# A change to a kernel

A Trainium2 kernel in raw Bass. Each change is traced through the code before it is run; then its result is given, and at the end why.

## The inputs

The reference program's inputs, by name, type and shape:

~~~text
x: float32 [64, 64, 256]
ctx_2048: float32 [64, 64, 256]
L0_attn_Wq: float32 [192, 256]
L0_attn_Wk: float32 [192, 256]
L0_attn_Wv: float32 [384, 256]
L0_attn_Wb: float32 [6, 256]
L0_attn_Wa: float32 [6, 256]
L0_attn_A_log: float32 [6]
L0_attn_dt_bias: float32 [6]
L0_attn_conv_wq: float32 [192, 4]
L0_attn_conv_wk: float32 [192, 4]
L0_attn_conv_wv: float32 [384, 4]
L0_attn_Wg: float32 [384, 256]
L0_attn_norm_w: float32 [64]
L0_attn_Wo: float32 [256, 384]
L0_xattn_w_in: float32 [192, 64]
L0_xattn_b_in: float32 [192]
L0_xattn_w_out: float32 [64, 64]
L0_xattn_b_out: float32 [64]
L0_xattn_w_ct: float32 [64, 64]
L0_xattn_b_ct: float32 [64]
L0_ffn_gate_weight: float32 [128, 256]
L0_ffn_gate_up_proj: float32 [48, 192, 256]
L0_ffn_down_proj: float32 [48, 256, 96]
L0_ffn_old_to_new: int32 [128]
~~~

## The kernel

This version passes the check below. Parts that the changes do not touch are left out, as marked.

~~~python
from contextlib import ExitStack
import numpy as np
import concourse.bass as bass
from concourse import mybir
F32 = mybir.dt.float32
BF16 = mybir.dt.bfloat16
I32 = mybir.dt.int32
ALU = mybir.AluOpType
ACT = mybir.ActivationFunctionType
AX = mybir.AxisListType
P = 128
TOKENS, HID = 4096, 256
TILES = TOKENS // P
T = 64
# ... lines 15 to 22 left out
def after(eng, sem, n):
    if not isinstance(n, int) or n > 0:
        eng.wait_ge(sem, n)
def delta_rule(nc, X, dram, sems):
    with ExitStack() as ctx:
        def sb(name, shape, dt=F32):
            return ctx.enter_context(nc.sbuf_tensor(name, shape, dt))
        def bank(name):
            return ctx.enter_context(nc.psum_tensor(name, [P, 512], F32))
        def sem(name):
            sems.append(nc.alloc_semaphore(name))
            return sems[-1]
        ident = sb("a_ident", [P, P])
# ... lines 36 to 49 left out
        st = sb("a_st", [P, 6])
        mv = sb("a_mv", [P, 2])
        lv = sb("a_lv", [P, 1])
        rstd = sb("a_rstd", [P, 1])
# ... lines 54 to 107 left out
        stats = sem("a_stats")
        rstd_s = sem("a_rstd")
# ... lines 110 to 186 left out
        def run_tiles(eng, both):
            with eng.Fori(0, TILES // 2 - 1) as t:
                both(2 * t, 0, True, True)
                both(2 * t + 1, 1, True, True)
            both(TILES - 2, 0, True, False)
            both(TILES - 1, 1, False, False)
# ... lines 193 to 381 left out
        def _(act):
            act.wait_ge(loaded, 16 * N_LOADS)
            nc.scalar.activation(ea[:, :], alog[:, :], ACT.Exp).then_inc(decay_e, 1)
            def A(i, p=0):
                def norm_rstd():
                    act.wait_ge(stats, 2 * (i + 1))
                    after(act, xn_s, i)
                    nc.scalar.activation(lv[:, :], mv[:, 1:2], ACT.Ln, bias=eps_ln[:, :]).then_inc(rstd_s, 1)
                    act.wait_ge(rstd_s, 2 * i + 1)
                    nc.scalar.activation(rstd[:, :], lv[:, :], ACT.Exp, scale=-0.5).then_inc(rstd_s, 1)
                def x_copy():
                    act.wait_ge(xt_mm, i + 1)
                    after(act, gate_mm, i)
                    nc.scalar.copy(xT[:, :, :].rearrange("p c t -> p (c t)"), a0[:, 0:HID]).then_inc(xt_s, 1)
# ... lines 396 to 402 left out
                def gate_tanh():
                    act.wait_ge(gate_mm, i + 1)
                    after(act, spl, 3 * i)
                    nc.scalar.activation(tg[:, :], a0[:, 0:VD + HEADS], ACT.Tanh, scale=0.5).then_inc(gate_th, 1)
                def conv_tanh():
                    act.wait_ge(conv, 4 * NCH * (i + 1))
                    after(act, silu_s, i)
                    nc.scalar.activation(th[:, :], y[:, :, :, :].rearrange("p c b t -> p (c b t)"), ACT.Tanh,
                                         scale=0.5).then_inc(tanh_s, 1)
# ... lines 412 to 416 left out
                def softplus():
                    act.wait_ge(spl, 3 * i + 2)
                    nc.scalar.activation(ez[:, :], az[:, :], ACT.Exp, scale=-1.0).then_inc(ez_s, 1)
                    act.wait_ge(ez_s, 2 * i + 1)
                    nc.scalar.activation(lz[:, :], ez[:, :], ACT.Ln, bias=1.0).then_inc(ez_s, 1)
                def inv_norms():
                    act.wait_ge(ss_mm, i + 1)
                    after(act, qk_s, i)
                    nc.scalar.activation(rl[:, :], a1[:, :], ACT.Ln, bias=eps_l2[:, :]).then_inc(rs_s, 1)
                    act.wait_ge(rs_s, 2 * i + 1)
                    nc.scalar.activation(rs[:, :], rl[:, :], ACT.Exp, scale=-0.5).then_inc(rs_s, 1)
                def v_copy():
# ... lines 429 to 431 left out
                    nc.scalar.copy(V[p][:, :], a1[:, 0:VD]).then_inc(v_s, 1)
                def decay():
                    for f in range(2):
                        act.wait_ge(d_mm[f], i + 1)
                        after(act, Eb_s[f], i)
                        nc.scalar.activation(E[:, f, :, :].rearrange("p h t -> p (h t)"), (a0, a1)[f][:, 0:H3],
                                             ACT.Exp).then_inc(E_s[f], 1)
                return (norm_rstd, x_copy), z_copy, gate_tanh, conv_tanh, softplus, squares, inv_norms, v_copy, decay
            def B(i, p):
# ... lines 441 to 463 left out
                def pv_copy():
                    for f in range(2):
                        act.wait_ge(Pv_mm[f], i + 1)
                        nc.scalar.copy(Pv[:, f, 0:3, :], diag(bA, f)[:, :, 0:DV]).then_inc(Pv_s[f], 1)
# ... lines 468 to 472 left out
                def o_rms():
                    act.wait_ge(oss_s, i + 1)
                    nc.scalar.activation(orl[:, :, :], oss[:, :, :], ACT.Ln, scale=1.0 / DV,
                                         bias=eps_rms[:, :]).then_inc(orr_s, 1)
                    act.wait_ge(orr_s, 2 * i + 1)
                    after(act, o1_s[1], i)
                    nc.scalar.activation(orr[:, :, :], orl[:, :, :], ACT.Exp, scale=-0.5).then_inc(orr_s, 1)
                def o_copy():
                    act.wait_ge(oT_mm, i + 1)
                    nc.scalar.copy(oT[:, :], bA[0][:, 0:VD]).then_inc(oT_s, 1)
# ... lines 483 to 533 left out
        def _(dve):
# ... lines 535 to 543 left out
            nc.vector.tensor_scalar(nega[:, :], ea[:, :], -1.0, None, ALU.mult).then_inc(decay_c, 1)
            nc.vector.tensor_scalar(nwh[:, :], nwh[:, :], 0.5, None, ALU.mult).then_inc(zeroed, 1)
            dve.wait_ge(zeroed, 8)
            dve.wait_ge(decay_c, 1)
            def A(i, p=0):
                xi = X[:, i, :] if isinstance(i, int) else X[:, bass.ds(i, 1), :].rearrange("p n d -> p (n d)")
                def norm():
                    after(dve, rstd_s, 2 * i)
                    nc.vector.bn_stats(st[:, :], xi).then_inc(stats, 1)
                    dve.wait_ge(stats, 2 * i + 1)
                    dve.sem_inc(held, 1)
                    nc.vector.bn_aggr(mv[:, :], st[:, :]).then_inc(stats, 1)
                def normalise():
                    dve.wait_ge(rstd_s, 2 * (i + 1))
                    after(dve, xt_mm, i)
                    nc.vector.tensor_scalar(xn[:, :], xi, mv[:, 0:1], rstd[:, 0:1], ALU.subtract, ALU.mult
                                            ).then_inc(xn_s, 1)
                def convolve(j, part):
# ... lines 562 to 565 left out
                    for c in range(4) if part == 0 else range(4, NCH):
                        if j == 0:
                            nc.vector.tensor_scalar(y[:, c, :, :], zp[:, c, :, 3:3 + T], cw[:, c, 3:4], None,
                                                    ALU.mult).then_inc(conv, 1)
                        else:
                            dve.wait_ge(conv, 4 * NCH * i + (j - 1) * NCH + c + 1)
                            nc.vector.scalar_tensor_tensor(out=y[:, c, :, :], in0=zp[:, c, :, 3 - j:3 - j + T],
                                                           scalar=cw[:, c, 3 - j:4 - j], in1=y[:, c, :, :],
                                                           op0=ALU.mult, op1=ALU.add).then_inc(conv, 1)
                def gates():
                    dve.wait_ge(gate_th, i + 1)
                    after(dve, gw_s, i)
                    nc.vector.scalar_tensor_tensor(out=gs[:, :], in0=tg[:, 0:VD], scalar=1.0, in1=a0[:, 0:VD],
                                                   op0=ALU.add, op1=ALU.mult).then_inc(gs_s, 1)
# ... lines 580 to 586 left out
                    nc.vector.scalar_tensor_tensor(out=az[:, :], in0=zz[:, :], scalar=-1.0, in1=zz[:, :],
                                                   op0=ALU.mult, op1=ALU.max).then_inc(spl, 1)
                def softplus():
# ... lines 590 to 593 left out
                    nc.vector.tensor_tensor(g[p][:, :], sp_[:, :], nega[:, :], ALU.mult).then_inc(g_s, 1)
                def silus():
# ... lines 596 to 598 left out
                    nc.vector.scalar_tensor_tensor(out=sy[:, :], in0=th[:, :], scalar=1.0,
                                                   in1=y[:, :, :, :].rearrange("p c b t -> p (c b t)"),
                                                   op0=ALU.add, op1=ALU.mult).then_inc(silu_s, 1)
                def norm_qk():
# ... lines 603 to 606 left out
                    nc.vector.tensor_tensor(qk[p][:, :, :].rearrange("p c t -> p (c t)"), sy[:, 0:QKC * P], rs[:, :],
                                            ALU.mult).then_inc(qk_s, 1)
                def k_heads():
# ... lines 610 to 613 left out
                    for h in range(HEADS):
                        nc.vector.tensor_scalar(kM[:, h, :], qk[p][:, 2 + h // 3, :], hmask[:, h % 3:h % 3 + 1], None,
                                                ALU.mult).then_inc(kM_s, 1)
                return (norm, normalise), convolve, gates, softplus, silus, norm_qk, k_heads
            def B(i, p):
                xi = X[:, i, :] if isinstance(i, int) else X[:, bass.ds(i, 1), :].rearrange("p n d -> p (n d)")
                def weigh():
                    for f in range(2):
                        dve.wait_ge(kk_mm[f], i + 1)
                        dve.wait_ge(EA_s[f], i + 1)
                        after(dve, LM_s[f], (LEVELS - 1) * i)
                        nc.vector.tensor_tensor(LT[:, f, :, :].rearrange("p h t -> p (h t)"), bA[f][:, 0:H3],
                                                EA[:, f, :, :].rearrange("p h t -> p (h t)"), ALU.mult
                                                ).then_inc(LT_s[f], 1)
                        dve.wait_ge(LT_s[f], i + 1)
                        after(dve, XU_mm[f], NL * i)
                        after(dve, U_mm[f], i)
                        nc.vector.tensor_tensor(LM[:, 0, f, :, :], LT[:, f, :, :],
                                                level[:, 0:1, :].to_broadcast([P, 3, P]), ALU.mult
                                                ).then_inc(L0_s[f], 1)
                        dve.wait_ge(L0_s[f], i + 1)
                        nc.vector.tensor_tensor(Xi[:, f, :, :], ident3, LM[:, 0, f, :, :], ALU.subtract
                                                ).then_inc(X1_s[f], 1)
                    for f in range(2):
                        dve.wait_ge(qk_mm[f], i + 1)
                        after(dve, O_mm[f], i)
                        nc.vector.tensor_tensor(AT[:, f, :, :].rearrange("p h t -> p (h t)"), bB[f][:, 0:H3],
                                                EA[:, f, :, :].rearrange("p h t -> p (h t)"), ALU.mult
                                                ).then_inc(AT_s[f], 1)
# ... lines 643 to 679 left out
                def o_norm():
                    for f in range(2):
# ... lines 682 to 684 left out
                        m = nc.vector.tensor_tensor(o1[:, f, :, :],
                                                    bP[f][:, 0:H3].rearrange("p (h d) -> p h d", d=P)[:, :, 0:DV],
                                                    orr[:, f, :].unsqueeze(2).to_broadcast([P, 3, DV]), ALU.mult)
# ... lines 688 to 692 left out
                    nc.vector.tensor_tensor(o2[:, :], o1[:, :, :, :].rearrange("p f h d -> p (f h d)"), gw[p][:, :],
                                            ALU.mult).then_inc(o2_s, 1)
                def add():
                    dve.wait_ge(out_mm, i + 1)
                    nc.vector.tensor_tensor(xi, xi, bB[0][:, 0:HID], ALU.add).then_inc(x_s, 1)
                return weigh, level_u, u_sub, o_sums, o_norm, add
            (norm, normalise), convolve, gates, softplus, silus, norm_qk, k_heads = A(0)
            norm()
            normalise()
# ... lines 702 to 711 left out
            def both(i, p, ahead, further):
                weigh, level_u, u_sub, o_sums, o_norm, add = B(i, p)
                if ahead:
                    _, convolve, gates, softplus, silus, norm_qk, k_heads = A(i + 1, 1 - p)
                weigh()
# ... lines 717 to 741 left out
            run_tiles(dve, both)
        @block.gpsimd
        def _(pool):
            pool.wait_ge(loaded, 16 * N_LOADS)
            pool.wait_ge(zeroed, 8)
            def gate_weight(i, p):
                pool.wait_ge(gs_s, i + 1)
                after(pool, o2_s, i - 1)
                nc.gpsimd.tensor_tensor(gw[p][:, :], gs[:, :], nwh[:, :], ALU.mult).then_inc(gw_s, 1)
            def decays(i, p):
                pool.wait_ge(g_s, i + 1)
                for f in range(2):
                    after(pool, d_mm[f], i)
                    nc.gpsimd.tensor_tensor(rD[:, f, :, :], upto[:, :].unsqueeze(1).to_broadcast([P, 3, P]),
                                            g[p][:, 3 * f:3 * f + 3].unsqueeze(2).to_broadcast([P, 3, P]), ALU.mult
                                            ).then_inc(rD_s[f], 1)
            def weights(i, p):
                for f in range(2):
                    pool.wait_ge(E_s[f], i + 1)
                    after(pool, EA_s[f], i)
                    nc.gpsimd.tensor_tensor(Eb[:, f, :, :], E[:, f, :, :],
                                            beta[p][:, 3 * f:3 * f + 3].unsqueeze(2).to_broadcast([P, 3, P]),
                                            ALU.mult).then_inc(Eb_s[f], 1)
# ... lines 765 to 767 left out
                    nc.gpsimd.tensor_tensor(EA[:, f, :, :], Eb[:, f, :, :],
                                            upto[:, :].unsqueeze(1).to_broadcast([P, 3, P]), ALU.mult
                                            ).then_inc(EA_s[f], 1)
            def levels(i, p):
                for l in range(1, LEVELS):
                    for f in range(2):
                        pool.wait_ge(LT_s[f], i + 1)
                        after(pool, Pv_mm[f], i)
                        nc.gpsimd.tensor_tensor(LM[:, l, f, :, :], LT[:, f, :, :],
                                                level[:, l:l + 1, :].to_broadcast([P, 3, P]), ALU.mult
# ... lines 778 to 787 left out
            run_tiles(pool, both)
# ... lines 789 to 802 left out
def banded_attention(nc, X, dram, sems):
    with ExitStack() as ctx:
        def sb(name, shape, dt=F32):
            return ctx.enter_context(nc.sbuf_tensor(name, shape, dt))
        def bank(name, dt=F32):
            return ctx.enter_context(nc.psum_tensor(name, [P, 2048 // (4 if dt == F32 else 2)], dt))
        def sem(name):
            sems.append(nc.alloc_semaphore(name))
            return sems[-1]
        UNITS = 2 * TILES
# ... lines 813 to 819 left out
        identb = sb("b_identb", [P, P], BF16)
# ... lines 821 to 832 left out
        ctxs = [sb(f"b_ctx{p}", [P, HID]) for p in range(2)]
        eps = sb("b_eps", [P, 1])
        st = sb("b_st", [P, 6])
        mv = sb("b_mv", [P, 2])
        lv = sb("b_lv", [P, 1])
        rstd = sb("b_rstd", [P, 1])
        xn = sb("b_xn", [P, HID])
# ... lines 840 to 856 left out
        yr = sb("b_yr", [P, HID])
        yy = sb("b_yy", [P, HID])
# ... lines 859 to 871 left out
        stats = sem("b_stats")
        rstd_s = sem("b_rstd")
# ... lines 874 to 903 left out
        def run_slots(slot):
            for k in range(4):
                slot(0, k)
            with slot.engine.Fori(1, UNITS // 4 - 1) as t:
# ... lines 908 to 915 left out
        def has_tile(t, k, ahead):
            return not isinstance(t, int) or 2 * t + k // 2 + ahead < TILES
        @block.sync
        def _(sp):
# ... lines 920 to 926 left out
            def stack(i, p, half):
# ... lines 928 to 932 left out
                sp.wait_ge(put[p], 16 * (half + 1))
# ... lines 934 to 941 left out
            def load_ctx(i, p):
                rows = dram["ctx"][i] if isinstance(i, int) else \
                    dram["ctx"][bass.ds(i, 1)].rearrange("n p d -> (n p) d")
# ... lines 945 to 968 left out
        def _(pe):
# ... lines 970 to 986 left out
            def maximum(u, b, p, n):
# ... lines 988 to 990 left out
                nc.tensor.matmul(o[:, 0:2 * SPAN].rearrange("p (h k) -> p h k", h=2), identb[:, :],
# ... lines 992 to 999 left out
            def turn_max(u):
                pe.wait_ge(np_s, 5 * (u + 1))
                after(pe, mt_s, u)
                for c in range(2):
                    m = nc.tensor.transpose(m2h[0:3 * NH, c * P:(c + 1) * P],
                                            NPt[:, c, :, :].rearrange("p j h -> p (j h)"), identb[:, :])
                m.then_inc(mt_mm, 1)
            def score(u, b, p, n):
# ... lines 1008 to 1010 left out
                nc.tensor.matmul(o[:, 0:2 * SPAN].rearrange("p (h k) -> p h k", h=2), identb[:, :],
# ... lines 1012 to 1019 left out
            def weigh(u, b, p, n):
                hp, kt = n // 2, n % 2
                pe.wait_ge(exp_s, SUB * u + n + 1)
                if n == 0:
                    after(pe, o_s, u)
                for h in range(2):
                    g = 2 * hp + h
                    r, c = 32 * (g % 4), (g // 4) * KEYS + kt * T
                    m = nc.tensor.matmul(bO[r:r + 32, c:c + SPAN], VA[p][:, kt, b * NH + g, :],
                                         PT[n % 4][:, h, :], start=(kt == 0), stop=(kt == 1),
                                         skip_group_check=True, tile_position=(0, r))
                m.then_inc(pv_mm, 1)
# ... lines 1032 to 1043 left out
            def slot(t, k):
                u, i, b, p = 4 * t + k, 2 * t + k // 2, k % 2, k // 2
                first = is_first(t, k)
                for n in range(SUB + 2):
# ... lines 1048 to 1050 left out
                    if n == 2 and not first:
                        if b == 0:
                            pe.wait_ge(r0_s, 2 * (i + 2) if has_tile(t, k, 1) else 2 * TILES)
# ... lines 1054 to 1062 left out
                    if n == 7 and not first:
                        if b == 0:
                            pe.wait_ge(v_s, i + 2 if has_tile(t, k, 1) else TILES)
# ... lines 1066 to 1080 left out
                    if n >= 2:
                        weigh(u, b, p, n - 2)
# ... lines 1083 to 1097 left out
            combine(TILES - 1)
        @block.scalar
        def _(act):
# ... lines 1101 to 1103 left out
            def norm(i):
                act.wait_ge(stats, 2 * (i + 1))
                nc.scalar.activation(lv[:, :], mv[:, 1:2], ACT.Ln, bias=eps[:, :]).then_inc(rstd_s, 1)
                act.wait_ge(rstd_s, 2 * i + 1)
                nc.scalar.activation(rstd[:, :], lv[:, :], ACT.Exp, scale=-0.5).then_inc(rstd_s, 1)
            def part(i, j):
                src, ready = ((r0, r0_s), (r1, r1_s), (r2, r2_s))[j]
                act.wait_ge(ready, (2 if j == 0 else 1) * (i + 1))
                nc.scalar.copy(parts[:, :, j, :], src[:, :].rearrange("p (w t) -> p w t", w=2)).then_inc(part_s[j], 1)
            def exps(u, n):
                act.wait_ge(s_mm, SUB * u + n + 1)
                after(act, pv_mm, SUB * u + n - 3)
                nc.scalar.activation(PT[n % 4][:, :, :].rearrange("p h t -> p (h t)"), bS[n % 2][:, 0:2 * SPAN],
                                     ACT.Exp).then_inc(exp_s, 1)
            def inverse_sums(u):
                act.wait_ge(den_mm, u + 1)
                after(act, on_s, u)
                nc.scalar.activation(lD[:, :], m0[:, :], ACT.Ln).then_inc(ln_s, 1)
                act.wait_ge(ln_s, 2 * u + 1)
                nc.scalar.activation(rDn[:, :], lD[:, :], ACT.Exp, scale=-1.0).then_inc(ln_s, 1)
            def relu(u, b, i):
                act.wait_ge(out_mm, u + 1)
                after(act, y_s, i)
                nc.scalar.activation(yr[b * T:(b + 1) * T, :], m1[b * T:(b + 1) * T, 0:KEYS], ACT.Relu,
                                     bias=bo[b * T:(b + 1) * T, :]).then_inc(relu_s, 1)
            def turned(u):
                act.wait_ge(mt_mm, u + 1)
                nc.scalar.copy(MT[:, :], m2h[0:3 * NH, 0:KEYS]).then_inc(mt_s, 1)
            def slot(t, k):
                u, i, b, p = 4 * t + k, 2 * t + k // 2, k % 2, k // 2
                first = is_first(t, k)
                for n in range(SUB):
                    if n == 7 and not first:
                        relu(u - 1, 1 - b, i - 1 if b == 0 else i)
                    exps(u, n)
# ... lines 1139 to 1148 left out
                if b == 0 and has_tile(t, k, 2):
                    norm(i + 2)
                if b == 1 and has_tile(t, k, 2):
                    part(i + 2, 1)
            norm(0)
            for j in range(3):
                part(0, j)
            norm(1)
# ... lines 1157 to 1163 left out
            relu(UNITS - 1, 1, TILES - 1)
        @block.vector
        def _(dve):
# ... lines 1167 to 1171 left out
            nc.vector.memset(eps[:, :], LN_EPS).then_inc(zeroed, 1)
            dve.wait_ge(loaded, 16 * 13)
            nc.vector.tensor_copy(identb[:, :], ident32[:, :]).then_inc(zeroed, 1)
            nc.vector.tensor_copy(band[:, :, :], band32[:, :, :]).then_inc(zeroed, 1)
            dve.wait_ge(zeroed, ZEROED)
            def tile_of(i):
                return X[:, i, :] if isinstance(i, int) else X[:, bass.ds(i, 1), :].rearrange("p n d -> p (n d)")
            def norm(i):
                nc.vector.bn_stats(st[:, :], tile_of(i)).then_inc(stats, 1)
                dve.wait_ge(stats, 2 * i + 1)
                dve.sem_inc(held, 1)
                nc.vector.bn_aggr(mv[:, :], st[:, :]).then_inc(stats, 1)
            def normalise(i):
                dve.wait_ge(rstd_s, 2 * (i + 1))
                after(dve, v_mm, i)
                nc.vector.tensor_scalar(xn[:, :], tile_of(i), mv[:, 0:1], rstd[:, 0:1], ALU.subtract, ALU.mult
                                        ).then_inc(xn_s, 1)
            def take_qk(i):
# ... lines 1190 to 1192 left out
                nc.vector.tensor_scalar(r0[:, 0:KEYS], m0[:, 0:KEYS], bq[:, 0:1], float(D8) ** -0.5,
                                        ALU.add, ALU.mult).then_inc(r0_s, 1)
# ... lines 1195 to 1215 left out
            def divide(u):
                dve.wait_ge(ln_s, 2 * (u + 1))
                after(dve, out_mm, u)
                nc.vector.tensor_tensor(On[:, :], Os[:, :], rDn[:, :], ALU.mult).then_inc(on_s, 1)
            def add(i):
                dve.wait_ge(ct_mm, i + 1)
                nc.vector.scalar_tensor_tensor(out=tile_of(i), in0=m2[:, 0:KEYS], scalar=bct[:, 0:1], in1=tile_of(i),
                                               op0=ALU.add, op1=ALU.add).then_inc(x_s, 1)
            def slot(t, k):
# ... lines 1225 to 1238 left out
                if b == 0 and has_tile(t, k, 2):
                    norm(i + 2)
# ... lines 1241 to 1243 left out
                if b == 0 and has_tile(t, k, 2):
                    normalise(i + 2)
            norm(0)
            normalise(0)
            take_qk(0)
            take_v(0, 0)
            norm(1)
            normalise(1)
# ... lines 1252 to 1257 left out
            add(TILES - 1)
        @block.gpsimd
        def _(pool):
# ... lines 1261 to 1263 left out
            def rest(i, j):
# ... lines 1265 to 1286 left out
            def times_ctx(i, p, half):
                pool.wait_ge(relu_s, 2 * (i + 1))
                pool.wait_ge(ctx_ld[p], 16 * (half + 1))
                after(pool, ct_mm, i)
                nc.gpsimd.tensor_tensor(yy[:, :], yr[:, :], ctxs[p][:, :], ALU.mult).then_inc(y_s, 1)
            def slot(t, k):
# ... lines 1293 to 1295 left out
                if b == 1 and has_tile(t, k, 2):
                    rest(i + 2, 0)
                    rest(i + 2, 1)
                if b == 0 and (not isinstance(t, int) or i >= 1):
                    times_ctx(i - 1, 1 - p, t - 1 + p)
            rest(0, 0)
            rest(0, 1)
            split_max(0)
            rest(1, 0)
            rest(1, 1)
            slot.engine = pool
            run_slots(slot)
            times_ctx(TILES - 1, 1, TILES // 2 - 1)
def attention_constants():
# ... lines 1310 to 1312 left out
    for half in range(2):
        query, key = half * P + r, half * 64 + c
        masks.append(np.where(np.abs(query - key) <= 64, 0.0, -1e30))
# ... lines 1316 to 1321 left out
def experts(nc, X, dram, sems, out):
    with ExitStack() as ctx:
        def sb(name, shape, dt=F32):
            return ctx.enter_context(nc.sbuf_tensor(name, shape, dt))
        def bank(name, dt=F32):
            return ctx.enter_context(nc.psum_tensor(name, [P, 512], dt))
        def sem(name):
            sems.append(nc.alloc_semaphore(name))
            return sems[-1]
        OLD, NEW, TOPK, CAP, INTER = 128, 48, 8, 96, 96
        ROW = HID + NEW
        HALF = TOKENS // 2
# ... lines 1334 to 1339 stand in the diff
        ramp = sb("e_ramp", [P, HALF])
        slotno = sb("e_slotno", [NEW, CAP])
        o2n = sb("e_o2n", [P, 1], I32)
        o2nf = sb("e_o2nf", [P, 1])
        perm = sb("e_perm", [P, NEW])
        gate = sb("e_gate", [P, HID])
# ... lines 1346 to 1366 stand in the diff
        first2 = sb("e_first2", [NEW, CAP])
        none = sb("e_none", [NEW, CAP])
        idf = sb("e_idf", [NEW, CAP])
        index = sb("e_index", [CAP, NEW], I32)
        gi = [sb(f"e_gi{k}", [CAP, 1], I32) for k in range(RING)]
        si = [sb(f"e_si{k}", [CAP, 1], I32) for k in range(2)]
        G = [sb(f"e_G{k}", [CAP, ROW]) for k in range(RING)]
        wgu = [sb(f"e_wgu{k}", [P, 2, 2 * INTER]) for k in range(RING)]
        wdn = [sb(f"e_wdn{k}", [INTER, HID]) for k in range(RING)]
# ... lines 1376 to 1378 left out
        Y = [sb(f"e_Y{p}", [CAP, HID]) for p in range(2)]
        bT = [bank(f"e_bT{p}") for p in range(2)]
        bL = [bank(f"e_bL{p}") for p in range(2)]
        bC = [bank(f"e_bC{p}") for p in range(2)]
        bD = [bank(f"e_bD{p}") for p in range(2)]
        rows = nc.dram_tensor("e_rows", [TOKENS + CAP, ROW], F32, kind="Internal").ap()
        acc = nc.dram_tensor("e_acc", [TOKENS + CAP, HID], F32, kind="Internal").ap()
# ... lines 1386 to 1390 left out
        stats = sem("e_stats")
        rstd_s = sem("e_rstd")
        h_s = sem("e_h")
        hT_mm = sem("e_hT_mm")
        hT_s = sem("e_hT")
        l_mm = sem("e_l_mm")
        lg_s = sem("e_lg")
        top_s = sem("e_top")
        rest_s = sem("e_rest")
        chosen_s = sem("e_chosen")
        ntop_s = sem("e_ntop")
        ex_s = sem("e_ex")
        em_s = sem("e_em")
        ei_s = sem("e_ei")
# ... lines 1405 to 1411 stand in the diff
        pick2 = sem("e_pick2")
        idf_s = sem("e_idf")
        id_mm = sem("e_id_mm")
        id_s = sem("e_id")
        gi_s = sem("e_gi")
        si_s = sem("e_si")
        fetched = [sem(f"e_fetched{k}") for k in range(RING)]
        w_ld = [sem(f"e_w_ld{k}") for k in range(RING)]
# ... lines 1420 to 1429 left out
        def tile_of(i):
            return X[:, i, :] if isinstance(i, int) else X[:, bass.ds(i, 1), :].rearrange("p n d -> p (n d)")
        @block.sync
        def _(sp):
            for dst, src in ((ident, "c_ident"), (names, "c_names"), (ramp, "c_ramp"), (slotno, "c_slotno"),
                             (gate, "w_gate"), (o2n, "old_to_new")):
                sp.dma_start(dst[:, :], dram[src]).then_inc(loaded, 16)
            for part in range(2):
                n = TILES // 2
# ... lines 1439 to 1442 left out
            sp.dma_start(acc[TOKENS:TOKENS + CAP, :], zrow[:, 0:HID]).then_inc(pad_out, 16)
            def load_weights(e, k):
                src_gu = dram["w_gu"][e] if isinstance(e, int) else \
                    dram["w_gu"][bass.ds(e, 1)].rearrange("n p c m -> (n p) c m")
                src_dn = dram["w_dn"][e] if isinstance(e, int) else \
                    dram["w_dn"][bass.ds(e, 1)].rearrange("n p m -> (n p) m")
                after(sp, dn_mm, e - RING + 1)
                sp.sem_inc(held, 1)
                sp.dma_start(wgu[k][:, :, :], src_gu).then_inc(w_ld[k], 16)
                sp.dma_start(wdn[k][:, :], src_dn).then_inc(w_ld[k], 16)
# ... lines 1453 to 1463 stand in the diff
                    load_weights(RING * t + k, k)
            sp.wait_ge(added, 16 * NEW)
            sp.dma_start(out, acc[0:TOKENS, :]).then_inc(final, 16)
# ... lines 1467 to 1486 stand in the diff
            pe.wait_ge(consts, 5)
            for c in range(2):
                m = nc.tensor.matmul(bT[0][:, c * NEW:(c + 1) * NEW], gate[:, c * P:(c + 1) * P], perm[:, :],
# ... lines 1490 to 1527 stand in the diff
            def expert(e, k, t):
                p = k % 2
                pe.wait_ge(fetched[k], 16 * (t + 1))
                after(pe, gt_s, e - 1)
                for c in range(2):
                    m = nc.tensor.transpose(bT[p][:, c * CAP:(c + 1) * CAP], G[k][:, c * P:(c + 1) * P],
                                            ident[0:CAP, 0:CAP])
                m.then_inc(gt_mm, 1)
            def expert_up(e, k, t):
# ... lines 1537 to 1540 left out
                for s in range(2):
                    for c in range(2):
                        m = nc.tensor.matmul(bL[p][0:INTER, s * CAP:(s + 1) * CAP],
# ... lines 1544 to 1546 left out
            def expert_down(e, k):
# ... lines 1548 to 1550 left out
                nc.tensor.matmul(bD[p][0:CAP, 0:HID], act_[p][:, :], wdn[k][:, :], start=True, stop=True
# ... lines 1552 to 1557 left out
                    expert_down(e, k)
            experts_of(0)
            with pe.Fori(1, NEW // RING) as t:
                experts_of(t)
        @block.scalar
        def _(act):
            nc.scalar.preload_act_table_set("natural_log_exp_and_others")
            act.wait_ge(loaded, 16 * 6)
# ... lines 1566 to 1584 stand in the diff
                after(act, gu_mm, e - 1)
                nc.scalar.copy(GT[p][:, :, :].rearrange("p c t -> p (c t)"), bT[p][:, 0:2 * CAP]).then_inc(gt_s, 1)
            def silu(e, k):
                p = k % 2
                act.wait_ge(gu_mm, e + 1)
                after(act, act_s, e - 1)
                nc.scalar.activation(sg[p][:, :], bL[p][0:INTER, 0:CAP], ACT.Silu).then_inc(sg_s, 1)
            def experts_of(t):
# ... lines 1593 to 1596 left out
            with act.Fori(1, NEW // RING) as t:
                experts_of(t)
        @block.vector
        def _(dve):
            nc.vector.memset(eps[:, :], LN_EPS).then_inc(consts, 1)
            nc.vector.memset(queue[:, :], 0.0).then_inc(consts, 1)
            nc.vector.memset(zrow[:, :], 0.0).then_inc(consts, 1)
            dve.wait_ge(loaded, 16 * 6)
            nc.vector.tensor_copy(identb[:, :], ident[:, :]).then_inc(consts, 1)
            nc.vector.tensor_copy(o2nf[:, :], o2n[:, :]).then_inc(pick, 1)
# ... lines 1607 to 1671 stand in the diff
                    dve.wait_ge(queue_s, TILES)
                nc.vector.max(first1[0:112, r * TOPK:(r + 1) * TOPK], queue[0:112, :]).then_inc(pick, 1)
                dve.wait_ge(pick, 2 + 2 * r)
                nc.vector.match_replace(out=queue[0:112, :], in_to_replace=first1[0:112, r * TOPK:(r + 1) * TOPK],
                                        in_values=queue[0:112, :], imm_value=-1.0).then_inc(pick, 1)
            dve.wait_ge(pick, 1 + 2 * ROUNDS)
            nc.vector.tensor_scalar(none[:, :], first1[0:NEW, :], 0.0, float(HALF), ALU.is_gt, ALU.mult
                                    ).then_inc(pick2, 1)
            nc.vector.tensor_copy(both2[:, CAP:2 * CAP], first1[64:64 + NEW, :]).then_inc(pick2, 1)
            dve.wait_ge(pick2, 2)
            nc.vector.tensor_tensor(both2[:, 0:CAP], first1[0:NEW, :], none[:, :], ALU.add).then_inc(pick2, 1)
            for r in range(ROUNDS):
                dve.wait_ge(pick2, 3 + 2 * r)
                nc.vector.max(first2[:, r * TOPK:(r + 1) * TOPK], both2[:, :]).then_inc(pick2, 1)
                dve.wait_ge(pick2, 4 + 2 * r)
                nc.vector.match_replace(out=both2[:, :], in_to_replace=first2[:, r * TOPK:(r + 1) * TOPK],
                                        in_values=both2[:, :], imm_value=-1.0).then_inc(pick2, 1)
# ... lines 1689 to 1691 left out
            nc.vector.tensor_tensor(none[:, :], none[:, :], slotno[:, :], ALU.mult).then_inc(idf_s, 1)
# ... lines 1693 to 1696 left out
            nc.vector.tensor_copy(index[:, :], bT[0][0:CAP, 0:NEW]).then_inc(id_s, 1)
            def gated(e, k):
# ... lines 1699 to 1701 left out
                nc.vector.tensor_tensor(act_[p][:, :], sg[p][:, :], bL[p][0:INTER, CAP:2 * CAP], ALU.mult
                                        ).then_inc(act_s, 1)
            def weighted(e, k):
# ... lines 1705 to 1707 left out
                nc.vector.tensor_scalar(Y[p][:, :], bD[p][0:CAP, 0:HID], G[k][:, bass.ds(e + HID, 1)], None,
                                        ALU.mult).then_inc(y_s, 1)
            def experts_of(t):
                for k in range(RING):
                    gated(RING * t + k, k)
                    weighted(RING * t + k, k)
            experts_of(0)
            with dve.Fori(1, NEW // RING) as t:
                experts_of(t)
# ... lines 1717 to 1724 stand in the diff
                after(pool, y_s, e - RING + 1)
                pool.sem_inc(held, 1)
                nc.gpsimd.tensor_copy(gi[k][:, :], index[:, bass.ds(e, 1)]).then_inc(gi_s, 1)
                pool.wait_ge(gi_s, e + 1)
                pool.sem_inc(held, 1)
                nc.gpsimd.indirect_dma_start(G[k][:, :], None, rows, bass.IndirectOffsetOnAxis(ap=gi[k][:, :], axis=0)
                                             ).then_inc(fetched[k], 16)
            def scatter(e, p):
                after(pool, added, 16 * e)
                pool.sem_inc(held, 1)
                nc.gpsimd.tensor_copy(si[p][:, :], index[:, bass.ds(e, 1)]).then_inc(si_s, 1)
# ... lines 1736 to 1738 left out
                nc.gpsimd.indirect_dma_start(acc, bass.IndirectOffsetOnAxis(ap=si[p][:, :], axis=0), Y[p][:, :], None,
# ... lines 1740 to 1745 left out
            with pool.Fori(1, NEW // RING - 1) as t:
# ... lines 1747 to 1749 left out
            for k in range(RING):
                e = NEW - RING + k
                if e + RING - 1 < NEW:
# ... lines 1753 to 1761 left out
def build(nc, dram, out):
    with nc.sbuf_tensor("x_residual", [P, TILES, HID], F32) as X:
# ... lines 1764 to 1768 left out
def laid_out(v):
# ... lines 1770 to 1791 left out
    return {
        "x": np.ascontiguousarray(v["x"].reshape(TOKENS, HID)),
        "w_qkv": np.ascontiguousarray(chunks(v["L0_attn_Wq"], v["L0_attn_Wk"], v["L0_attn_Wv"])
                                      .reshape(NCH * P, HID).T),
# ... lines 1796 to 1801 left out
        "ctx": np.ascontiguousarray(v["ctx_2048"].reshape(TILES, P, HID)),
# ... lines 1803 to 1816 left out
def kernel(**inputs):
# ... lines 1818 to 1826 left out
    out = nc.dram_tensor("out_dram", (TOKENS, HID), F32, kind="ExternalOutput").ap()
# ... lines 1828 to 1830 left out
~~~

## The check

Each version is built for the chip and then run in the instruction-level simulator with its race detector on. The run must end, and the outputs must be finite and agree with the reference within bounds. A version can fail by a data race, a semaphore race, a deadlock, NaN or inf, wrong values, a read of memory that it has not written, or a refusal by the build. The simulator fills memory that was never written with NaN and refuses most reads of bytes that still belong to an earlier tile.

## Change 1, to the kernel above

~~~diff
--- before.py
+++ after.py
@@ -1334,6 +1334,7 @@
         HT = TILES // 2
         ROUNDS = CAP // TOPK
         RING = 4
+        BUFS = 4
         ident = sb("e_ident", [P, P])
         identb = sb("e_identb", [P, P], BF16)
         names = sb("e_names", [P, NEW])
@@ -1346,21 +1347,21 @@
         gT = sb("e_gT", [P, 2, NEW])
         eps = sb("e_eps", [P, 1])
         zrow = sb("e_zrow", [CAP, ROW])
-        st = [sb(f"e_st{p}", [P, 6]) for p in range(2)]
-        mv = [sb(f"e_mv{p}", [P, 2]) for p in range(2)]
-        lv = [sb(f"e_lv{p}", [P, 1]) for p in range(2)]
-        rstd = [sb(f"e_rstd{p}", [P, 1]) for p in range(2)]
-        hw = [sb(f"e_hw{p}", [P, ROW]) for p in range(2)]
+        st = [sb(f"e_st{p}", [P, 6]) for p in range(BUFS)]
+        mv = [sb(f"e_mv{p}", [P, 2]) for p in range(BUFS)]
+        lv = [sb(f"e_lv{p}", [P, 1]) for p in range(BUFS)]
+        rstd = [sb(f"e_rstd{p}", [P, 1]) for p in range(BUFS)]
+        hw = [sb(f"e_hw{p}", [P, ROW]) for p in range(BUFS)]
         hT = [sb(f"e_hT{p}", [P, 2, P]) for p in range(2)]
-        lg = [sb(f"e_lg{p}", [P, NEW]) for p in range(2)]
-        top = [sb(f"e_top{p}", [P, TOPK]) for p in range(2)]
-        rest = [sb(f"e_rest{p}", [P, NEW]) for p in range(2)]
-        chosen = [sb(f"e_chosen{p}", [P, NEW], BF16) for p in range(2)]
-        ntop = [sb(f"e_ntop{p}", [P, 1]) for p in range(2)]
-        ex = [sb(f"e_ex{p}", [P, NEW]) for p in range(2)]
-        em = [sb(f"e_em{p}", [P, NEW]) for p in range(2)]
-        es = [sb(f"e_es{p}", [P, 1]) for p in range(2)]
-        ei = [sb(f"e_ei{p}", [P, 1]) for p in range(2)]
+        lg = [sb(f"e_lg{p}", [P, NEW]) for p in range(BUFS)]
+        top = [sb(f"e_top{p}", [P, TOPK]) for p in range(BUFS)]
+        rest = [sb(f"e_rest{p}", [P, NEW]) for p in range(BUFS)]
+        chosen = [sb(f"e_chosen{p}", [P, NEW], BF16) for p in range(BUFS)]
+        ntop = [sb(f"e_ntop{p}", [P, 1]) for p in range(BUFS)]
+        ex = [sb(f"e_ex{p}", [P, NEW]) for p in range(BUFS)]
+        em = [sb(f"e_em{p}", [P, NEW]) for p in range(BUFS)]
+        es = [sb(f"e_es{p}", [P, 1]) for p in range(BUFS)]
+        ei = [sb(f"e_ei{p}", [P, 1]) for p in range(BUFS)]
         queue = sb("e_queue", [P, HALF])
         first1 = sb("e_first1", [P, CAP])
         both2 = sb("e_both2", [NEW, 2 * CAP])
@@ -1405,7 +1406,7 @@
         w_s = sem("e_w")
         c_mm = sem("e_c_mm")
         queue_s = sem("e_queue")
-        rows_out = [sem(f"e_rows_out{p}") for p in range(2)]
+        rows_out = [sem(f"e_rows_out{p}") for p in range(BUFS)]
         acc_out = sem("e_acc_out")
         pad_out = sem("e_pad_out")
         pick = sem("e_pick")
@@ -1453,11 +1454,11 @@
             for e in range(RING):
                 load_weights(e, e)
             rows_t = rows[0:TOKENS, :].rearrange("(n p) d -> n p d", p=P)
-            with sp.Fori(0, TILES // 2) as t:
-                for p in range(2):
-                    sp.wait_ge(w_s, 2 * t + p + 1)
+            with sp.Fori(0, TILES // BUFS) as t:
+                for p in range(BUFS):
+                    sp.wait_ge(w_s, BUFS * t + p + 1)
                     sp.sem_inc(held, 1)
-                    sp.dma_start(rows_t[bass.ds(2 * t + p, 1)].rearrange("n p d -> (n p) d"), hw[p][:, :]
+                    sp.dma_start(rows_t[bass.ds(BUFS * t + p, 1)].rearrange("n p d -> (n p) d"), hw[p][:, :]
                                  ).then_inc(rows_out[p], 16)
             with sp.Fori(1, NEW // RING) as t:
                 for k in range(RING):
@@ -1467,20 +1468,18 @@
             sp.wait_ge(final, 16)
             sp.wait_ge(pad_out, 32)
             sp.wait_ge(acc_out, 32)
-            for p in range(2):
-                sp.wait_ge(rows_out[p], 16 * HT)
-        def run_tiles(eng, stage_a, stage_b):
-            stage_a(0, 0)
-            for i in range(2):
-                stage_a(i + 1, (i + 1) % 2)
-                stage_b(i, i % 2)
-            with eng.Fori(1, TILES // 2 - 1) as t:
-                for p in range(2):
-                    stage_a(2 * t + p + 1, 1 - p)
-                    stage_b(2 * t + p, p)
-            stage_a(TILES - 1, 1)
-            stage_b(TILES - 2, 0)
-            stage_b(TILES - 1, 1)
+            for p in range(BUFS):
+                sp.wait_ge(rows_out[p], 16 * (TILES // BUFS))
+        def run_tiles(eng, step):
+            quads = HT // BUFS
+            for p in range(BUFS):
+                step(0, p, 0, TILES)
+            for half in range(2):
+                with eng.Fori(1 - half, quads - half) as t:
+                    for p in range(BUFS):
+                        step(t, p, half, TILES)
+            for p in range(BUFS):
+                step(quads - 1, p, 1, BUFS - 1 - p)
         @block.tensor
         def _(pe):
             pe.wait_ge(loaded, 16 * 6)
@@ -1490,38 +1489,34 @@
                                      start=True, stop=True)
             m.then_inc(gT_mm, 1)
             pe.wait_ge(gT_s, 1)
-            def turn(i, p):
+            def turn(i, b):
                 pe.wait_ge(h_s, i + 1)
                 after(pe, hT_s, i - 1)
                 for c in range(2):
-                    m = nc.tensor.transpose(bT[p][:, c * P:(c + 1) * P], hw[p][:, c * P:(c + 1) * P], ident[:, :])
+                    m = nc.tensor.transpose(bT[b % 2][:, c * P:(c + 1) * P], hw[b][:, c * P:(c + 1) * P], ident[:, :])
                 m.then_inc(hT_mm, 1)
-            def route(i, p):
+            def route(i, b):
                 pe.wait_ge(hT_s, i + 1)
                 after(pe, lg_s, i - 1)
                 for c in range(2):
-                    m = nc.tensor.matmul(bL[p][:, 0:NEW], hT[p][:, c, :], gT[:, c, :], start=(c == 0), stop=(c == 1))
+                    m = nc.tensor.matmul(bL[b % 2][:, 0:NEW], hT[b % 2][:, c, :], gT[:, c, :],
+                                         start=(c == 0), stop=(c == 1))
                 m.then_inc(l_mm, 1)
-            def turn_chosen(i, p, half):
+            def turn_chosen(i, b, half):
                 pe.wait_ge(chosen_s, i + 1)
                 after(pe, queue_s, i - 1)
-                nc.tensor.matmul(bC[p][64 * half:64 * half + NEW, 0:P], chosen[p][:, :], identb[:, :],
+                nc.tensor.matmul(bC[b % 2][64 * half:64 * half + NEW, 0:P], chosen[b][:, :], identb[:, :],
                                  start=True, stop=True).then_inc(c_mm, 1)
-            def step(t, p, half, more=True):
-                i = 2 * t + p + half * HT
-                if more:
-                    turn(i + 1, 1 - p)
-                route(i, p)
+            def step(t, p, half, left):
+                i = BUFS * t + p + half * HT
                 turn_chosen(i, p, half)
-            turn(0, 0)
-            step(0, 0, 0)
-            step(0, 1, 0)
-            for half in range(2):
-                with pe.Fori(1 - half, HT // 2 - half) as t:
-                    for p in range(2):
-                        step(t, p, half)
-            step(HT // 2 - 1, 0, 1)
-            step(HT // 2 - 1, 1, 1, more=False)
+                if left > 1:
+                    turn(i + 2, (p + 2) % BUFS)
+                    route(i + 2, (p + 2) % BUFS)
+            for i in range(2):
+                turn(i, i)
+                route(i, i)
+            run_tiles(pe, step)
             pe.wait_ge(idf_s, 3)
             nc.tensor.transpose(bT[0][0:CAP, 0:NEW], idf[:, :], ident[0:NEW, 0:NEW]).then_inc(id_mm, 1)
             pe.wait_ge(id_s, 1)
@@ -1566,19 +1561,33 @@
             act.wait_ge(consts, 5)
             act.wait_ge(gT_mm, 1)
             nc.scalar.copy(gT[:, :, :].rearrange("p c n -> p (c n)"), bT[0][:, 0:2 * NEW]).then_inc(gT_s, 1)
-            def norm(i, p):
+            def norm(i, b):
                 act.wait_ge(stats, 2 * (i + 1))
-                nc.scalar.activation(lv[p][:, :], mv[p][:, 1:2], ACT.Ln, bias=eps[:, :]).then_inc(rstd_s, 1)
+                nc.scalar.activation(lv[b][:, :], mv[b][:, 1:2], ACT.Ln, bias=eps[:, :]).then_inc(rstd_s, 1)
                 act.wait_ge(rstd_s, 2 * i + 1)
-                nc.scalar.activation(rstd[p][:, :], lv[p][:, :], ACT.Exp, scale=-0.5).then_inc(rstd_s, 1)
-            def route(i, p):
+                nc.scalar.activation(rstd[b][:, :], lv[b][:, :], ACT.Exp, scale=-0.5).then_inc(rstd_s, 1)
+            def take_turned(i, b):
                 act.wait_ge(hT_mm, i + 1)
                 after(act, l_mm, i - 1)
-                nc.scalar.copy(hT[p][:, :, :].rearrange("p c t -> p (c t)"), bT[p][:, 0:2 * P]).then_inc(hT_s, 1)
+                nc.scalar.copy(hT[b % 2][:, :, :].rearrange("p c t -> p (c t)"), bT[b % 2][:, 0:2 * P]
+                               ).then_inc(hT_s, 1)
+            def exps(i, b):
                 act.wait_ge(ntop_s, i + 1)
-                after(act, em_s, i - 1)
-                nc.scalar.activation(ex[p][:, :], lg[p][:, :], ACT.Exp, bias=ntop[p][:, :]).then_inc(ex_s, 1)
-            run_tiles(act, norm, route)
+                after(act, em_s, i - BUFS + 1)
+                nc.scalar.activation(ex[b][:, :], lg[b][:, :], ACT.Exp, bias=ntop[b][:, :]).then_inc(ex_s, 1)
+            def step(t, p, half, left):
+                i = BUFS * t + p + half * HT
+                if left > 1:
+                    norm(i + 2, (p + 2) % BUFS)
+                if left > 0:
+                    exps(i + 1, (p + 1) % BUFS)
+                if left > 1:
+                    take_turned(i + 2, (p + 2) % BUFS)
+            for i in range(2):
+                norm(i, i)
+                take_turned(i, i)
+            exps(0, 0)
+            run_tiles(act, step)
             def gather_turned(e, k):
                 p = k % 2
                 act.wait_ge(gt_mm, e + 1)
@@ -1607,65 +1616,77 @@
             dve.wait_ge(pick, 1)
             nc.vector.tensor_scalar(perm[:, :], names[:, :], o2nf[:, 0:1], None, ALU.is_equal).then_inc(consts, 1)
             dve.wait_ge(consts, 5)
-            def norm(i, p):
-                after(dve, rstd_s, 2 * (i - 1))
-                nc.vector.bn_stats(st[p][:, :], tile_of(i)).then_inc(stats, 1)
+            def norm(i, b):
+                after(dve, rstd_s, 2 * (i - BUFS + 1))
+                nc.vector.bn_stats(st[b][:, :], tile_of(i)).then_inc(stats, 1)
                 dve.wait_ge(stats, 2 * i + 1)
                 dve.sem_inc(held, 1)
-                nc.vector.bn_aggr(mv[p][:, :], st[p][:, :]).then_inc(stats, 1)
-            def normalise(i, p, before):
+                nc.vector.bn_aggr(mv[b][:, :], st[b][:, :]).then_inc(stats, 1)
+            def normalise(i, b, before):
                 dve.wait_ge(rstd_s, 2 * (i + 1))
-                after(dve, hT_mm, i - 1)
-                after(dve, rows_out[p], 16 * before)
-                nc.vector.tensor_scalar(hw[p][:, 0:HID], tile_of(i), mv[p][:, 0:1], rstd[p][:, 0:1],
+                after(dve, hT_mm, i - BUFS + 1)
+                after(dve, rows_out[b], 16 * before)
+                nc.vector.tensor_scalar(hw[b][:, 0:HID], tile_of(i), mv[b][:, 0:1], rstd[b][:, 0:1],
                                         ALU.subtract, ALU.mult).then_inc(h_s, 1)
-            def choose(i, p):
+            def logits(i, b):
                 dve.wait_ge(l_mm, i + 1)
-                after(dve, ex_s, i - 1)
-                nc.vector.tensor_copy(lg[p][:, :], bL[p][:, 0:NEW]).then_inc(lg_s, 1)
+                after(dve, ex_s, i - BUFS + 1)
+                nc.vector.tensor_copy(lg[b][:, :], bL[b % 2][:, 0:NEW]).then_inc(lg_s, 1)
+            def choose(i, b):
                 dve.wait_ge(lg_s, i + 1)
                 dve.sem_inc(held, 1)
-                nc.vector.max(top[p][:, :], lg[p][:, :]).then_inc(top_s, 1)
+                nc.vector.max(top[b][:, :], lg[b][:, :]).then_inc(top_s, 1)
                 dve.wait_ge(top_s, i + 1)
-                nc.vector.tensor_scalar(ntop[p][:, :], top[p][:, 0:1], -1.0, None, ALU.mult).then_inc(ntop_s, 1)
-                nc.vector.match_replace(out=rest[p][:, :], in_to_replace=top[p][:, :], in_values=lg[p][:, :],
+                nc.vector.tensor_scalar(ntop[b][:, :], top[b][:, 0:1], -1.0, None, ALU.mult).then_inc(ntop_s, 1)
+                nc.vector.match_replace(out=rest[b][:, :], in_to_replace=top[b][:, :], in_values=lg[b][:, :],
                                         imm_value=-3e38).then_inc(rest_s, 1)
+            def mark(i, b):
                 dve.wait_ge(rest_s, i + 1)
-                after(dve, c_mm, i - 1)
-                nc.vector.tensor_tensor(chosen[p][:, :], rest[p][:, :], lg[p][:, :], ALU.not_equal
+                after(dve, c_mm, i - BUFS + 1)
+                nc.vector.tensor_tensor(chosen[b][:, :], rest[b][:, :], lg[b][:, :], ALU.not_equal
                                         ).then_inc(chosen_s, 1)
+            def mask(i, b):
                 dve.wait_ge(ex_s, i + 1)
                 dve.wait_ge(chosen_s, i + 1)
-                nc.vector.scalar_tensor_tensor(out=em[p][:, :], in0=ex[p][:, :], scalar=1.0, in1=chosen[p][:, :],
-                                               op0=ALU.mult, op1=ALU.mult, accum_out=es[p][:, :]).then_inc(em_s, 1)
+                nc.vector.scalar_tensor_tensor(out=em[b][:, :], in0=ex[b][:, :], scalar=1.0, in1=chosen[b][:, :],
+                                               op0=ALU.mult, op1=ALU.mult, accum_out=es[b][:, :]).then_inc(em_s, 1)
+            def invert(i, b):
                 dve.wait_ge(em_s, i + 1)
-                nc.vector.reciprocal(ei[p][:, :], es[p][:, :]).then_inc(ei_s, 1)
+                nc.vector.reciprocal(ei[b][:, :], es[b][:, :]).then_inc(ei_s, 1)
+            def weigh(i, b):
                 dve.wait_ge(ei_s, i + 1)
-                nc.vector.tensor_scalar(hw[p][:, HID:ROW], em[p][:, :], ei[p][:, 0:1], None, ALU.mult
+                nc.vector.tensor_scalar(hw[b][:, HID:ROW], em[b][:, :], ei[b][:, 0:1], None, ALU.mult
                                         ).then_inc(w_s, 1)
-            def enqueue(i, p, half, col):
+            def enqueue(i, b, half, col):
                 dve.wait_ge(c_mm, i + 1)
                 r = 64 * half
                 where = bass.ds(col, P)
-                nc.vector.tensor_tensor(queue[r:r + NEW, where], bC[p][r:r + NEW, 0:P], ramp[r:r + NEW, where],
+                nc.vector.tensor_tensor(queue[r:r + NEW, where], bC[b % 2][r:r + NEW, 0:P], ramp[r:r + NEW, where],
                                         ALU.mult).then_inc(queue_s, 1)
-            def step(t, p, half, more=True):
-                i = 2 * t + p + half * HT
-                if more:
-                    norm(i + 1, 1 - p)
-                    normalise(i + 1, 1 - p, t + p + half * HT // 2)
-                choose(i, p)
-                enqueue(i, p, half, (2 * t + p) * P)
-            norm(0, 0)
-            normalise(0, 0, 0)
-            step(0, 0, 0)
-            step(0, 1, 0)
-            for half in range(2):
-                with dve.Fori(1 - half, HT // 2 - half) as t:
-                    for p in range(2):
-                        step(t, p, half)
-            step(HT // 2 - 1, 0, 1)
-            step(HT // 2 - 1, 1, 1, more=False)
+            def step(t, p, half, left):
+                i = BUFS * t + p + half * HT
+                b1, b2 = (p + 1) % BUFS, (p + 2) % BUFS
+                if left > 0:
+                    logits(i + 1, b1)
+                if left > 1:
+                    norm(i + 2, b2)
+                mask(i, p)
+                if left > 0:
+                    choose(i + 1, b1)
+                invert(i, p)
+                enqueue(i, p, half, (BUFS * t + p) * P)
+                if left > 1:
+                    normalise(i + 2, b2, t + (p + 2) // BUFS + half * HT // BUFS)
+                weigh(i, p)
+                if left > 0:
+                    mark(i + 1, b1)
+            for i in range(2):
+                norm(i, i)
+                normalise(i, i, 0)
+            logits(0, 0)
+            choose(0, 0)
+            mark(0, 0)
+            run_tiles(dve, step)
             for r in range(ROUNDS):
                 dve.wait_ge(pick, 1 + 2 * r)
                 if r == 0:
@@ -1717,8 +1738,8 @@
         @block.gpsimd
         def _(pool):
             pool.wait_ge(id_s, 1)
-            for p in range(2):
-                pool.wait_ge(rows_out[p], 16 * HT)
+            for p in range(BUFS):
+                pool.wait_ge(rows_out[p], 16 * (TILES // BUFS))
             pool.wait_ge(acc_out, 32)
             pool.wait_ge(pad_out, 32)
             def fetch(e, k):
~~~

### Trace

1. The diff in order.
 - `BUFS = 4`.
 - `st`, `mv`, `lv`, `rstd`, `hw`, `lg`, `top`, `rest`, `chosen`, `ntop`, `ex`, `em`, `es`, `ei` go from two copies to four; `hT`, `bT`, `bL`, `bC` stay at two.
 - `rows_out` becomes four semaphores.
 - The sync row loop runs by fours, with final waits `16 * (TILES // BUFS)`.
 - `run_tiles` becomes a prologue, two loops and a tail calling `step`.
 - PE: `turn`, `route`, `turn_chosen` take `b`, with PSUM index `b % 2`; its step order is new.
 - ACT: `norm`, `exps`, `take_turned` and a new `step`.
 - DVE: `choose` is split into `logits`, `choose`, `mark`, `mask`, `invert`, `weigh`, pipelined by two tiles.
 - Pool waits on four `rows_out`.

2. Tile coverage. TILES = 32, HT = 16, `quads` = 4. The static start gives tiles 0..3. Half 0, `Fori(1, 4)`, gives 4..15. Half 1, `Fori(0, 3)`, gives 16..27. The tail `step(3, p, 1, 3 - p)` gives 28..31 with left 3, 2, 1, 0. Since 16 is a multiple of 4, i mod 4 = p everywhere. Lookahead i+2 runs for 28 and 29 (tiles 30, 31) and stops; lookahead i+1 runs for 28..30 and stops at 31. With the prologue doing tiles 0 and 1, each stage sees every tile once. Coverage closes.

3. Are the `rows_out` counts right? Buffer b carries tiles b, b+4, and so on: eight DMAs, reaching 128 = `16 * (TILES // BUFS)`. For tile j = i+2, `t + (p + 2) // BUFS + half * HT // BUFS` is j // 4: t=0,p=2 gives 1 (tile 4); t=3,p=2,half 0 gives 4 (tile 16); tile 31 (t=3,p=1,half 1) gives 7. The next DMA on b needs `w_s` of tile j, whose `weigh` follows `normalise(j)`, so only one DMA per semaphore is in flight. That satisfies the Trainium skill's DMA page, which warns that two DMAs sharing a semaphore can fill each other's counts.

4. Two-copy PSUM banks under `b % 2`. `turn(i)` writes `bT[b % 2]` after `hT_s >= i-1`, so ACT's copy of tile i-2 is finished. `route(i)` writes `bL[b % 2]` after `lg_s >= i-1`, so `logits(i-2)` is finished. `turn_chosen(i)` waits `queue_s >= i-1`, so `enqueue(i-2)` has left `bC`. With i=17: `bC[1]` rows 64:112 are written after `queue_s >= 16`, which covers tile 15. `take_turned(i)` waits `l_mm >= i-1` before `hT[b % 2]` is rewritten. The first `bT[0]` use sits behind `gT_s >= 1`. No bank pair is left open.

5. Four-copy buffers, reuse of tile i-4.
 - `norm(i)` waits `rstd_s >= 2(i-3)`, both activations of tile i-4; that covers `mv`, `lv`, and `st` through its aggregate. Is `rstd[b]`/`mv[b]` still being read by `normalise(i-4)`? DVE's own `logits(i-4)` waited on `l_mm`, which descends from `h_s` of that tile, long before `norm(i)`. Closed.
 - `hw[b][:, 0:HID]`: `hT_mm >= i-3` covers PE's read, `rows_out[b]` the DMA's.
 - `lg[b]`, `ntop[b]`: `logits(i)` waits `ex_s >= i-3`; the DVE readers of `lg` were passed by `rest_s` and `chosen_s` waits.
 - `ex[b]`: ACT waits `em_s >= i-3`. `chosen[b]`: `mark` waits `c_mm >= i-3`, and `invert(i-4)` waited on the `em_s` of the mask that read it.
 - `em[b]`, `ei[b]`: their last reader is `weigh(i-4)`. `normalise(i)`, issued in step i-2, waited for the row DMA that follows that `w_s`; `mask(i)` comes in step i. Closed.

6. Reads after writes on one engine. The Trainium skill's VectorE page says a same-engine read after write can be stale without a semaphore. `choose` waits `lg_s`; its `ntop` and `match_replace` wait `top_s`; `mark` waits `rest_s`; `mask` waits `ex_s` and `chosen_s`; `invert` waits `em_s`; `weigh` waits `ei_s`, and its `em` read is covered by invert's wait. `bn_aggr` waits `stats >= 2i+1`. Every pair has its wait. ACT's `Exp` waits `rstd_s >= 2i+1`.

7. Could `stats >= 2(i+1)` be met by a wrong increment? `bn_stats(i+1)` is issued only after `normalise(i)`, which waited for ACT's second `rstd_s` of tile i, in the prologue too. So the count identifies `bn_aggr(i)`. Likewise `rstd_s >= 2i+1` cannot be reached by later work.

8. Deadlock, prologue. DVE: norm 0, normalise 0, norm 1, normalise 1, logits 0, choose 0, mark 0. ACT: norm 0, take_turned 0, norm 1, take_turned 1, exps 0. PE: turn 0, route 0, turn 1, route 1. `take_turned(0)` needs turn 0, which needs normalise 0, which needs ACT norm 0, already issued. norm 1 then follows; `exps(0)` needs `ntop_s >= 1` from choose 0, which needs `l_mm >= 1`. It drains.

9. Deadlock, middle step i=10. DVE `logits(11)` needs `route(11)`, in PE step 9: that needs mark 9 (DVE step 8), normalise 11 (DVE step 9) and `take_turned(11)` (ACT step 9, after `exps(10)`, fed by `choose(10)` in DVE step 9). `mask(10)` needs `exps(10)`. `enqueue(10)` needs `turn_chosen(10)`, the first PE item of step 10, fed by mark 10 in DVE step 9. `normalise(12)` needs ACT `norm(12)`, first in ACT step 10 and fed by DVE's `norm(12)` earlier in this step; its `rows_out[0] >= 48` needs weigh 8. `exps(11)` needs `choose(11)` and `em_s >= 8`. All edges point backwards.

10. Tail. Step 30: DVE does logits 31, mask 30, choose 31, invert, enqueue, weigh, mark 31; ACT does exps 31; PE does turn_chosen 30. Step 31: mask, invert, enqueue, weigh. `queue_s` reaches 32 = `TILES` before the first `max`. `bT[0]` is reused after `idf_s >= 3`, and PE already saw `hT_s >= 31`, so tile 30's copy is done.

11. Queue columns: `(BUFS * t + p) * P` runs 0..1920, ending at 2048 = HALF; rows are 0:48 or 64:112. Operands and engines are unchanged in kind: one PSUM input per DVE instruction, no Pool access to PSUM. Growth is about 4.3 KiB per partition beside a 32 KiB residual and two 8 KiB arrays, which is small. Two more semaphores are allocated; how the earlier phases release theirs is left out.

12. Weighing. No fault was met. The riskiest new access is the rewrite of `hw[b]` by `normalise(i + 2)` while an older row DMA may read it, closed by `after(dve, rows_out[b], 16 * before)` with `before` = j // 4. The remaining doubt lies in the unseen semaphore total. The forecast is a pass.

Verdict before the run: it passes the check (chance of passing: 91 in 100).

### Result

The version passed the check.

## Why change 1 passed

A near version deadlocked:

~~~text
DeadlockException: Deadlock detected!
simulate(): machine quiescent with 11 timeline(s) still parked — deadlock:
  Core 0: DVE waits for PE, PE waits for DVE.
  The program has branches, so an instruction said to be still to come may never run.
  Core 0: DVE is stuck at I-6755 (TensorTensor, kernel.py:1665): e_c_mm (Sem120) is 0 and must be >= 1. PE I-6057 (Matmult, kernel.py:1508) would add 1, but comes 3 instructions after I-6053, where PE is stuck; 15 more instructions would add to it.
[cut]
~~~

From that version to this one:

~~~diff
--- before.py
+++ after.py
@@ -1510,8 +1510,7 @@
             def step(t, p, half, left):
                 i = BUFS * t + p + half * HT
+                turn_chosen(i, p, half)
                 if left > 1:
                     turn(i + 2, (p + 2) % BUFS)
-                turn_chosen(i, p, half)
-                if left > 1:
                     route(i + 2, (p + 2) % BUFS)
             for i in range(2):
~~~

The riskiest spot was the ring between PE and DVE inside one step. In DVE's `step`, `enqueue(i, p, half, ...)` waits `c_mm >= i + 1` and stands before `normalise(i + 2, ...)`. That normalise raises `h_s` to i + 3, which `turn(i + 2, ...)` awaits. PE must therefore issue `turn_chosen(i, p, half)` before `turn(i + 2, ...)`, and the passing version puts it first.

The near version put the turn first. At i = 0 PE waits for `h_s >= 3`, which comes from `normalise(2)`. DVE has not reached that, because `enqueue(0)` waits for `c_mm >= 1`. The message shows this state: DVE stuck at a TensorTensor, `e_c_mm` at 0 needing 1, and Matmult I-6057 coming 3 instructions after I-6053, where PE is stuck. The part shown does not print the semaphore PE waits on, but it says that PE waits for DVE. Of the waits before that Matmult, `hT_s` is raised by ACT and `chosen_s >= 1` is already met by `mark(0, 0)`, so it is `h_s`.

In the passing order `turn_chosen(0)` needs only `chosen_s >= 1`, and `mark(0, 0)` supplies it in the prologue. Later, `mark(i + 1, b1)` in the step before supplies it. The deciding rule comes from the code: each engine works through its waits in program order, so a wait must not precede the increment that its own supplier needs.

On a chip. No chip run of this version is shown, and a pass in the simulator leaves that open.

The trace in hindsight. The forecast was right. Step 9 decided it: `enqueue(10)` needs `turn_chosen(10)`, "the first PE item of step 10", fed by `mark(10)` in DVE step 9. It also places `normalise(12)` in the same DVE step, though it does not spell out that PE's turn of tile 12 would close a ring if it came first.

Step 11 is false in one number: "about 4.3 KiB". Two added copies of 2,164 bytes make 4,328 bytes, 4.2 KiB; nothing hangs on it.

Steps 11 and 12 left the semaphore total to unprinted lines; the pass settles that doubt for the build.

To carry over. When stages are software-pipelined across engines, check for each step that an engine's wait on a lookahead tile does not precede the increment that the supplier of that tile needs first for the current tile.
